# Gated cross-attention followed by a quantised gated SiLU feed-forward block

A Trainium2 kernel in raw Bass, and a series of changes to it. Each change is traced through the code, then its result is given.

The kernel walks over `NG` groups of 512 rows, and each of the five engines runs its own copy of the group loop. In the first phase rows are normalised, split into high and low 16-bit parts, projected to queries, keys and values, and passed through a softmax with its maximum; the gated residual goes to `out` through `xres`. The second phase reads those rows back into the two halves of `x2`, quantises them, forms the gate and up products in `spair`, spills `hb` to DRAM, and then reads it back and quantises it for the down projection and adds the residual. Only counting semaphores order the engines: an instruction or DMA can raise one when it completes, and `wait` holds a consumer, or a producer that reuses a buffer, until the count for its group is reached.

## The inputs

The reference program's inputs, by name, type and shape:

~~~text
x: float32 [32, 256, 512]
ctx_1024: float32 [32, 256, 512]
g_xattn: float32 [1]
g_ffn: float32 [1]
L0_xattn_Wq: float32 [512, 512]
L0_xattn_bq: float32 [512]
L0_xattn_Wk: float32 [512, 512]
L0_xattn_bk: float32 [512]
L0_xattn_Wv: float32 [512, 512]
L0_xattn_bv: float32 [512]
L0_xattn_Wo: float32 [512, 512]
L0_xattn_bo: float32 [512]
L0_ffn_clip_x: float32 [1]
L0_ffn_clip_down: float32 [1]
L0_ffn_w_gate: float32 [1408, 512]
L0_ffn_w_up: float32 [1408, 512]
L0_ffn_w_down: float32 [512, 1408]
~~~

## The kernel

This version passes the check below. Parts that the changes do not touch are left out, as marked.

~~~python
from contextlib import ExitStack
import concourse.bass as bass
from concourse import mybir
F32 = mybir.dt.float32
F16 = mybir.dt.float16
BF16 = mybir.dt.bfloat16
ALU = mybir.AluOpType
ACT = mybir.ActivationFunctionType
AX_X = mybir.AxisListType.X
RMAX = bass.bass_isa.ReduceOp.max
P = 128
WS = 16.0
QMAX = 127.0
MAGIC = 1.5 * 2.0 ** 23
EPS = 1e-5
HIST = ("hi", "lo")
def gated_block_kernel(nc, x, ctx, g_xattn, g_ffn, Wq, bq, Wk, bk, Wv, bv, Wo, bo,
                       clip_x, clip_down, w_gate, w_up, w_down, out):
    B, S, D = x.shape
    I = w_gate.shape[0]
    H = 16
    DK = D // H
    G = 2 * S
    NG = B * S // G
    NT = G // P
    KC = D // P
    HPC = P // DK
    IC = I // P
    KH = S // P
    NU = H * 2 // 2
    NGR = NU // 2
    assert G == 512 and KC == 4 and NT == 4 and I % P == 0 and KH == 2
    SC = WS * WS
    STK = 6 * HPC * 16
    xg = x.rearrange("b s d -> (b s) d").rearrange("(g t p) d -> g p t d", t=NT, p=P)
    cg = ctx.rearrange("b s d -> (b s) d").rearrange("(g t p) d -> g p t d", t=NT, p=P)
    og = out.rearrange("b s d -> (b s) d").rearrange("(g t p) d -> g p t d", t=NT, p=P)
    h_dram = nc.dram_tensor("h_spill", [NG, P, IC * G], F32, kind="Internal").ap()
    es = ExitStack()
    with es:
        sem_names = {}
        def sem(name):
            return es.enter_context(nc.semaphore(name))
        def alloc(stack, name, shape, dt):
            return stack.enter_context(nc.sbuf_tensor(name, shape, dt))
        id32 = alloc(es, "id32", [P, P], F32)
        id16 = alloc(es, "id16", [P, P], F16)
        idb = alloc(es, "idb", [P, P], BF16)
        ones32 = alloc(es, "ones32", [P, P], F32)
# ... lines 50 to 53 left out
        def col(k):
            return small[:, k:k + 1]
        (GX, GF, CX, CD, TGX, TGX256, TGF, M1, M1A, SIGX, SIGD, SX, INVX, M2, M2A, SH, INVH,
         CDN, EX, ED, EX1, ED1, S1, S2) = range(24)
# ... lines 58 to 103 left out
        diag = alloc(p2, "diag", [P, KC, P], F32)
        csb = alloc(p2, "csb", [P, D], F32)
        amaxh = alloc(p2, "amaxh", [P, NG], F32)
        x2 = alloc(p2, "x2", [P, 2, NT, D], F32)
        xq = alloc(p2, "xq", [P, NT, D], BF16)
        xqT = alloc(p2, "xqT", [P, 2, KC, G], BF16)
        sil = alloc(p2, "sil", [P, 2, G], F32)
        hb = alloc(p2, "hb", [P, 2, IC * G], F32)
        hq = alloc(p2, "hq", [P, 2, IC * G], BF16)
        y = alloc(p2, "y", [P, 2, NT, D], F32)
        p2.close()
        pbs = [es.enter_context(nc.psum_tensor(f"bank{n}", [P, 512], F32)) for n in range(4, 8)]
        spair = [es.enter_context(nc.psum_tensor(f"spair{n}", [P, 2, 512], F32)) for n in range(2)]
        obank = pbs[0]
        pj = pbs[1:4]
        waits_passed = sem("waits_passed")
        ident_zero = sem("ident_zero")
        ident_ready = sem("ident_ready")
        small_in = sem("small_in")
        bias_in = sem("bias_in")
        tanh_done = sem("tanh_done")
        const_done = sem("const_done")
        stack_ready = sem("stack_ready")
        w_in = sem("w_in")
        w_hi = sem("w_hi")
        w_lo = sem("w_lo")
        w_turned = sem("w_turned")
        w_ready = sem("w_ready")
        x_in = sem("x_in")
        c_in = sem("c_in")
        x_stats = sem("x_stats")
# ... lines 135 to 151 left out
        max_mm = sem("max_mm")
        max_done = sem("max_done")
        mT_mm = sem("mT_mm")
        mT_ready = sem("mT_ready")
# ... lines 156 to 159 left out
        recip_done = sem("recip_done")
        norm_done = sem("norm_done")
        o_hi = sem("o_hi")
        o_lo = sem("o_lo")
        v_mm = sem("v_mm")
        v_ready = sem("v_ready")
        o_mm = sem("o_mm")
        res_in = sem("res_in")
        res_bias = sem("res_bias")
# ... lines 169 to 171 left out
        x1_mv = sem("x1_mv")
        x1_rstd = sem("x1_rstd")
        x1_dev = sem("x1_dev")
        x1_max = sem("x1_max")
# ... lines 176 to 191 left out
        sc_step = sem("sc_step")
        f_in = [sem(f"f_in{n}") for n in range(2)]
        f_norm = sem("f_norm")
        f_round = sem("f_round")
        f_top = sem("f_top")
        f_int = sem("f_int")
        f_turned = sem("f_turned")
        f_ready = sem("f_ready")
        gu_mm = sem("gu_mm")
        silu_done = sem("silu_done")
        h_done = sem("h_done")
        h_max = sem("h_max")
        h_out = [sem(f"h_out{n}") for n in range(2)]
        m2_part = sem("m2_part")
        m2_all = sem("m2_all")
        h_in = [sem(f"h_in{n}") for n in range(2)]
        r_in = [sem(f"r_in{n}") for n in range(2)]
        hr_done = sem("hr_done")
        ht_done = sem("ht_done")
        hq_ready = sem("hq_ready")
        d_mm = sem("d_mm")
        y_scaled = sem("y_scaled")
        y_ready = sem("y_ready")
        y_out = [sem(f"y_out{n}") for n in range(2)]
        def wait(eng, sem, value, alone=False):
            if isinstance(value, int):
                if value > 0:
                    eng.wait_ge(sem, value)
                return
            eng.wait_ge(sem, value)
            if alone:
                eng.sem_inc(waits_passed, 1)
        block = es.enter_context(nc.Block())
        w_nat = [w.rearrange("(t p) d -> p t d", p=P) for w in (Wq, Wk, Wv, Wo)]
        ffn_nat = [w_gate.rearrange("(t p) d -> p t d", p=P), w_up.rearrange("(t p) d -> p t d", p=P),
                   w_down.rearrange("(t p) d -> p t d", p=P)]
        ffn_half = [0, 1, 0]
        def ffn_view(m):
            nt = IC if m < 2 else KC
            return (hb[:, ffn_half[m], :].rearrange("p (t d) -> p t d", t=nt),
                    hq[:, ffn_half[m], :].rearrange("p (t d) -> p t d", t=nt), nt)
        @block.sync
        def _(sp):
            sp.dma_start(small[:, GX:GX + 1], g_xattn.partition_broadcast(P)).then_inc(small_in, 16)
            sp.dma_start(small[:, GF:GF + 1], g_ffn.partition_broadcast(P)).then_inc(small_in, 16)
            sp.dma_start(small[:, CX:CX + 1], clip_x.partition_broadcast(P)).then_inc(small_in, 16)
            sp.dma_start(small[:, CD:CD + 1], clip_down.partition_broadcast(P)).then_inc(small_in, 16)
# ... lines 239 to 246 left out
            def load_x(n):
                wait(sp, x_hi, n, alone=True)
                wait(sp, x_lo, n, alone=True)
                sp.dma_start(xbuf[:, :, :], xg[n]).then_inc(x_in, 16)
            def load_c(n):
                wait(sp, c_hi, n, alone=True)
                wait(sp, c_lo, n, alone=True)
                sp.dma_start(cbuf[:, :, :], cg[n]).then_inc(c_in, 16)
            def stack(i, j, c):
                wait(sp, qk_hi, i * 8 + 2 * c + 2, alone=True)
                wait(sp, qk_lo, i * 8 + 2 * c + 2, alone=True)
                if j is not None:
                    wait(sp, s_mm, j * NU + 4 * c + 4, alone=True)
                for j4 in range(HPC):
                    h = HPC * c + j4
                    rows = slice(DK * j4, DK * j4 + DK)
                    for src, w, dst, quad in ((qkh, 0, qst, 0), (qkh, 0, qst, 1), (qkl, 0, qst, 2),
                                              (qkh, 1, kst, 0), (qkl, 1, kst, 1), (qkh, 1, kst, 2)):
                        sp.dma_start(dst[DK * quad:DK * quad + DK, h, :], src[rows, c, w, :]).then_inc(stacked[c], 16)
            def mrow(i):
                wait(sp, mT_ready, i + 1, alone=True)
                sp.dma_start(qst[96:97, :, :].rearrange("o h (r q) -> o (h r) q", q=P),
                             mT[:, :]).then_inc(mrow_in, 16)
            def load_res(j):
                wait(sp, x1_stored, j * 16, alone=True)
                wait(sp, x1_dev, j * NT, alone=True)
                sp.dma_start(xres[:, :, :], xg[j]).then_inc(res_in, 16)
            def store_x1(j):
                wait(sp, x1_ready, j * NT + NT, alone=True)
                sp.dma_start(og[j], xres[:, :, :]).then_inc(x1_stored, 16)
            wait(sp, w_hi, 4)
            wait(sp, w_lo, 4)
# ... lines 279 to 289 left out
            def body(i, j, nxt):
                for c in range(KC):
                    stack(i, j, c)
                    if c == 1 and nxt is not None:
                        load_x(nxt)
                        load_c(nxt)
                store_x1(j)
                mrow(i)
                load_res(j + 1)
            with sp.Fori(1, NG - 2) as i:
                body(i, i - 1, i + 2)
            body(NG - 2, NG - 3, None)
            body(NG - 1, NG - 2, None)
            store_x1(NG - 1)
            wait(sp, x1_stored, NG * 16)
            sp.drain().then_inc(phase1, 1)
            wait(sp, phase1, 5)
            for m in range(3):
                if m == 2:
                    wait(sp, fw_round, IC)
                    wait(sp, fw_top, 1)
                sp.dma_start(ffn_view(m)[0], ffn_nat[m]).then_inc(fw_in, 16)
                wait(sp, fw_in, 16 * (m + 1))
            def store_h(n, par):
                wait(sp, h_done, (n + 1) * IC, alone=True)
                sp.dma_start(h_dram[n], hb[:, par, :]).then_inc(h_out[par], 16)
            sp.dma_start(x2[:, 0, :, :], og[0]).then_inc(f_in[0], 16)
            sp.dma_start(x2[:, 1, :, :], og[1]).then_inc(f_in[1], 16)
            with sp.Fori(0, NG // 2 - 1) as i:
                for par in range(2):
                    wait(sp, f_top, 2 * i + par + 1, alone=True)
                    sp.dma_start(x2[:, par, :, :], og[2 * i + (par + 2)]).then_inc(f_in[par], 16)
                    store_h(2 * i + par, par)
            store_h(NG - 2, 0)
            store_h(NG - 1, 1)
            wait(sp, h_out[0], 16 * (NG // 2))
            wait(sp, h_out[1], 16 * (NG // 2))
            wait(sp, h_max, NG)
            wait(sp, f_top, NG)
            for par in range(2):
                sp.dma_start(hb[:, par, :], h_dram[par]).then_inc(h_in[par], 16)
                sp.dma_start(x2[:, par, :, :], og[par]).then_inc(r_in[par], 16)
            def store_y(n, r, par):
                wait(sp, y_ready, (n + 1) * NT, alone=True)
                sp.dma_start(og[n], y[:, par, :, :]).then_inc(y_out[par], 16)
            with sp.Fori(0, NG // 2 - 1) as i:
                for par in range(2):
                    wait(sp, ht_done, 2 * i + par + 1, alone=True)
                    sp.dma_start(hb[:, par, :], h_dram[2 * i + (par + 2)]).then_inc(h_in[par], 16)
                    store_y(2 * i + par, i, par)
                    sp.dma_start(x2[:, par, :, :], og[2 * i + (par + 2)]).then_inc(r_in[par], 16)
            store_y(NG - 2, NG // 2 - 1, 0)
            store_y(NG - 1, NG // 2 - 1, 1)
            wait(sp, y_out[0], 16 * (NG // 2))
            wait(sp, y_out[1], 16 * (NG // 2))
        @block.gpsimd
        def _(pool):
# ... lines 347 to 350 left out
            for t in (id32, id16, idb):
                pool.affine_select(out=t[:, :], in_=t[:, :], compare_op=ALU.not_equal, fill=1.0, base=0,
                                   pattern=[[-1, P]], channel_multiplier=1).then_inc(ident_ready, 1)
            def low_parts(n):
                wait(pool, x_hi, n + 1)
                wait(pool, turned, n * 8)
                pool.tensor_tensor(xl[:, :, :], xbuf[:, :, :], xh[:, :, :], ALU.subtract).then_inc(x_lo, 1)
                wait(pool, c_hi, n + 1)
                pool.tensor_tensor(cl[:, :, :], cbuf[:, :, :], ch[:, :, :], ALU.subtract).then_inc(c_lo, 1)
            def root(n, which):
                src, dst, moments, done = ((mv, rstd, x_mv, x_rstd), (mv2, r2, x1_mv, x1_rstd))[which]
                wait(pool, moments, n * NT + NT, alone=True)
                pool.tensor_scalar(ve[:, which, :], src[:, :, 1], EPS, None, ALU.add).then_inc(var_eps[which], 1)
                wait(pool, root_exp[which], n + 1)
                a = [nw[:, which, k, :] for k in range(4)]
                r0 = rt[:, which, :]
                pool.tensor_tensor(a[0], r0, r0, ALU.mult).then_inc(newton[which], 1)
                wait(pool, newton[which], n * 3 + 1)
                pool.tensor_tensor(a[1], a[0], ve[:, which, :], ALU.mult).then_inc(newton[which], 1)
                wait(pool, newton[which], n * 3 + 2, alone=True)
                pool.tensor_scalar(a[2], a[1], -0.5, 1.5, ALU.mult, ALU.add).then_inc(newton[which], 1)
                wait(pool, newton[which], n * 3 + 3)
                pool.tensor_tensor(dst[:, :], r0, a[2], ALU.mult).then_inc(done, 1)
            def x_rstds(n):
                root(n, 0)
            def o_low(j, g):
                c, b = g // 2, g % 2
                wait(pool, norm_done, j * NGR + g + 1)
                wait(pool, o_hi, j * NGR + g + 1)
                wait(pool, v_mm, j * NT + NT)
                pool.tensor_tensor(ol[:, c, b * S:b * S + S], o32[:, g % 2, :], oh[:, c, b * S:b * S + S],
                                   ALU.subtract).then_inc(o_lo, 1)
            def residual(j):
                wait(pool, res_in, j * 16 + 16)
                for t in range(NT):
                    pool.tensor_tensor(xres[:, t, :], xres[:, t, :], tgbo[:, :], ALU.add).then_inc(res_bias, 1)
            def x1_rstds(j):
                root(j, 1)
            pool.wait_ge(const_done, 5)
            x_rstds(0)
            low_parts(0)
            x_rstds(1)
            low_parts(1)
            def body(j, nxt):
                residual(j)
                if nxt is not None:
                    x_rstds(nxt)
                for g in range(NGR):
                    o_low(j, g)
                    if g == 2 and nxt is not None:
                        low_parts(nxt)
                x1_rstds(j)
            with pool.Fori(1, NG - 1) as i:
                body(i - 1, i + 1)
            body(NG - 2, None)
# ... lines 406 to 411 left out
            def add_res(n, r, par):
                wait(pool, r_in[par], r * 16 + 16)
                for t in range(NT):
                    wait(pool, y_scaled, n * NT + t + 1)
                    pool.tensor_tensor(y[:, par, t, :], y[:, par, t, :], x2[:, par, t, :], ALU.add).then_inc(y_ready, 1)
            with pool.Fori(0, NG // 2) as i:
                for par in range(2):
                    add_res(2 * i + par, i, par)
        @block.scalar
        def _(act):
# ... lines 422 to 430 left out
            def root(n, which):
                wait(act, var_eps[which], n + 1)
                act.activation(rt[:, which, :], ve[:, which, :], ACT.Ln).then_inc(root_ln[which], 1)
                wait(act, root_ln[which], n + 1)
                act.activation(rt[:, which, :], rt[:, which, :], ACT.Exp, scale=-0.5).then_inc(root_exp[which], 1)
            def high_parts(n):
                wait(act, c_in, n * 16 + 16)
                wait(act, turned, n * 8)
                act.activation(ch[:, :, :], cbuf[:, :, :], ACT.Copy).then_inc(c_hi, 1)
                wait(act, x_norm, n * NT + NT)
                act.activation(xh[:, :, :], xbuf[:, :, :], ACT.Copy).then_inc(x_hi, 1)
            def qk_high(i, g):
                c, w = g // 2, g % 2
                wait(act, qk_mm, i * 8 + g + 1)
                wait(act, stacked[c], i * STK)
                act.activation(qkh[:, c, w, :], pj[g % 3][:, :], ACT.Identity,
                               bias=bqk[:, w, c:c + 1]).then_inc(qk_hi, 1)
            def exps(j, u):
                wait(act, s_mm, j * NU + u + 1)
                wait(act, pv_mm, j * NGR + u // 2 - 1 + 2)
                act.activation(pr[:, u % 4, :, :, :].rearrange("p a b q -> p (a b q)"),
                               spair[u % 2][:, :, :].rearrange("p a q -> p (a q)"), ACT.Exp,
                               scale=1.0 / (SC * float(DK) ** 0.5)).then_inc(exp_done, 1)
            def o_high(j, g):
                c, b = g // 2, g % 2
                wait(act, norm_done, j * NGR + g + 1)
                wait(act, v_mm, j * NT + NT)
                act.activation(oh[:, c, b * S:b * S + S], o32[:, g % 2, :], ACT.Copy).then_inc(o_hi, 1)
            def mT_copy(i):
                wait(act, mT_mm, i + 1)
                wait(act, mrow_in, i * 16)
                act.activation(mT[:, :], obank[0:H * 2 * KH, 0:P], ACT.Copy, scale=-1.0 / SC).then_inc(mT_ready, 1)
            act.wait_ge(const_done, 5)
            root(0, 0)
            high_parts(0)
            for g in range(8):
                qk_high(0, g)
            root(1, 0)
            high_parts(1)
            mT_copy(0)
            def body(i, j, nxt):
                if i is not None:
# ... lines 473 to 477 left out
                if i is not None:
                    qk_high(i, 1)
                for g in range(NGR - 1):
                    exps(j, 2 * g + 2)
                    exps(j, 2 * g + 3)
# ... lines 483 to 485 left out
                    if g == 2 and nxt is not None:
                        high_parts(nxt)
                o_high(j, NGR - 1)
                if i is not None:
                    mT_copy(i)
                root(j, 1)
            with act.Fori(1, NG - 1) as i:
                body(i, i - 1, i + 1)
            body(NG - 1, NG - 2, None)
# ... lines 495 to 502 left out
            def silu(n, par, t):
                k = par * IC + t
                wait(act, gu_mm, n * 2 * IC + 2 * t + 1)
                wait(act, h_done, n * IC + t - 1)
                act.activation(sil[:, k % 2, :], spair[k % 2][:, 0, :], ACT.Silu,
                               scale=gsc[:, 0, t:t + 1]).then_inc(silu_done, 1)
# ... lines 509 to 511 left out
            for t in range(IC):
                silu(1, 1, t)
            with act.Fori(1, NG // 2) as i:
                for par in range(2):
                    for t in range(IC):
                        silu(2 * i + par, par, t)
            act.wait_ge(sc_step, 6)
            with act.Fori(0, NG // 2) as i:
                for par in range(2):
                    wait(act, h_in[par], i * 16 + 16)
# ... lines 522 to 524 left out
        def _(dve):
# ... lines 526 to 553 left out
            def x_prep_stats(n):
                wait(dve, x_in, n * 16 + 16)
                wait(dve, x_rstd, n)
                for t in range(NT):
                    dve.bn_stats(bst[:, t, :], xbuf[:, t, :]).then_inc(x_stats, 1)
                wait(dve, x_norm, n * NT, alone=True)
                for t in range(NT):
                    wait(dve, x_stats, n * NT + t + 1, alone=True)
                    dve.bn_aggr(mv[:, t, :], bst[:, t, :]).then_inc(x_mv, 1)
            def x_prep_norm(n):
                wait(dve, x_rstd, n + 1)
                wait(dve, x_mv, n * NT + NT)
                for t in range(NT):
                    dve.tensor_scalar(xbuf[:, t, :], xbuf[:, t, :], mv[:, t, 0:1], rstd[:, t:t + 1],
                                      ALU.subtract, ALU.mult).then_inc(x_norm, 1)
            def turn_copy(n, k, dst, bank):
                wait(dve, turned, n * 8 + k + 1)
                dve.tensor_copy(dst[:, k % 4, :, :].rearrange("p a e -> p (a e)"),
                                pj[bank][:, :].bitcast(F16)).then_inc(xT_ready, 1)
            def qk_low(i, g):
                c, w = g // 2, g % 2
                wait(dve, qk_hi, i * 8 + g + 1)
                dve.scalar_tensor_tensor(out=qkl[:, c, w, :], in0=pj[g % 3][:, :], scalar=bqk[:, w, c:c + 1],
                                         in1=qkh[:, c, w, :], op0=ALU.add, op1=ALU.subtract).then_inc(qk_lo, 1)
            def v_copy(i, t):
                wait(dve, v_mm, i * NT + t + 1)
                dve.scalar_tensor_tensor(out=v[:, t, :], in0=pj[(2 + t) % 3][:, :], scalar=1.0 / WS,
                                         in1=bvb[:, :], op0=ALU.mult, op1=ALU.add).then_inc(v_ready, 1)
            def norm(j, g):
                wait(dve, pv_mm, j * NGR + g + 1 + 2)
                if g >= 2:
                    wait(dve, o_hi, j * NGR + g - 1)
                    wait(dve, o_lo, j * NGR + g - 1)
                dve.reciprocal(rs[:, g % 2, :], obank[:, S:2 * S]).then_inc(recip_done, 1)
                wait(dve, recip_done, j * NGR + g + 1)
                dve.tensor_tensor(o32[:, g % 2, :], obank[:, 0:S], rs[:, g % 2, :], ALU.mult).then_inc(norm_done, 1)
            def key_max(i, u):
                c, b, half = u // 4, (u // 2) % 2, u % 2
                h = HPC * c + 2 * half
                wait(dve, max_mm, i * NU + u + 1)
                dve.tensor_reduce(mx[:, h:h + 2, b, :], spair[u % 2][:, :, :].rearrange("p a (q k) -> p a q k", q=KH),
                                  AX_X, ALU.max).then_inc(max_done, 1)
            def x1_tile(j, t):
                wait(dve, o_mm, j * NT + t + 1)
                wait(dve, res_bias, j * NT + t + 1)
                dve.scalar_tensor_tensor(out=xres[:, t, :], in0=pj[(t) % 3][:, :],
                                         scalar=small[:, TGX256:TGX256 + 1], in1=xres[:, t, :],
                                         op0=ALU.mult, op1=ALU.add).then_inc(x1_ready, 1)
            def x1_measure(j):
                for t in range(NT):
                    wait(dve, x1_ready, j * NT + t + 1)
                    dve.bn_stats(bst2[:, t, :], xres[:, t, :]).then_inc(x1_stats, 1)
                for t in range(NT):
                    wait(dve, x1_stats, j * NT + t + 1, alone=True)
                    dve.bn_aggr(mv2[:, t, :], bst2[:, t, :]).then_inc(x1_mv, 1)
            def x1_spread(j):
                wait(dve, x1_rstd, j + 1)
                wait(dve, x1_mv, j * NT + NT)
                for t in range(NT):
                    dve.tensor_scalar(ndev[:, t, :], xres[:, t, :], mv2[:, t, 0:1], r2[:, t:t + 1],
                                      ALU.subtract, ALU.mult).then_inc(x1_dev, 1)
                at = bass.ds(j * NT, NT)
                dve.tensor_copy(mean2[:, at], mv2[:, :, 0])
                dve.tensor_copy(rstd2[:, at], r2[:, :])
                wait(dve, x1_dev, j * NT + NT)
                dve.tensor_reduce(amax2[:, at], ndev[:, :, :], AX_X, ALU.max,
                                  apply_absolute_value=True).then_inc(x1_max, 1)
            def prep_turns(n, first):
                for k in range(8):
                    turn_copy(n, k, xT if k < 4 else cT, (first + k) % 3)
# ... lines 624 to 640 left out
            def body(i, j, nxt):
                if i is not None:
# ... lines 643 to 645 left out
                    qk_low(i, 1)
                for g in range(NGR - 1):
                    if g == 1 and nxt is not None:
                        x_prep_norm(nxt)
# ... lines 650 to 652 left out
                if i is not None:
                    key_max(i, 0)
                    key_max(i, 1)
                norm(j, NGR - 1)
                for t in range(NT):
                    if i is not None:
# ... lines 659 to 669 left out
                x1_spread(j)
            with dve.Fori(1, NG - 1) as i:
                body(i, i - 1, i + 1)
            body(NG - 1, NG - 2, None)
# ... lines 674 to 713 left out
            def f_quant(n, r, par):
                wait(dve, f_in[par], r * 16 + 16)
                for t in range(NT):
                    at = bass.ds(n * NT + t, 1)
                    dve.tensor_scalar(x2[:, par, t, :], x2[:, par, t, :], mean2[:, at], rstd2[:, at],
                                      ALU.subtract, ALU.mult).then_inc(f_norm, 1)
                wait(dve, f_norm, n * NT + NT)
                dve.tensor_scalar(x2[:, par, :, :], x2[:, par, :, :], small[:, INVX:INVX + 1], MAGIC,
                                  ALU.mult, ALU.add).then_inc(f_round, 1)
                wait(dve, f_round, n + 1)
                wait(dve, f_turned, n * 2)
                dve.tensor_scalar(xq[:, :, :], x2[:, par, :, :], MAGIC, QMAX, ALU.subtract, ALU.min).then_inc(f_top, 1)
                wait(dve, f_top, n + 1)
                dve.tensor_scalar(xq[:, :, :], xq[:, :, :], -QMAX - 1.0, None, ALU.max).then_inc(f_int, 1)
            def f_copy(n, par):
                for s in range(2):
                    wait(dve, f_turned, n * 2 + s + 1)
                    dve.tensor_copy(xqT[:, par, 2 * s:2 * s + 2, :].rearrange("p a e -> p (a e)"),
                                    pj[s][:, :].bitcast(BF16)).then_inc(f_ready, 1)
            def h_tile(n, par, t):
                k = par * IC + t
                wait(dve, silu_done, n * IC + t + 1)
                wait(dve, gu_mm, n * 2 * IC + 2 * t + 2)
                dve.scalar_tensor_tensor(out=hb[:, par, t * G:t * G + G], in0=spair[k % 2][:, 1, :],
                                         scalar=gsc[:, 1, t:t + 1], in1=sil[:, k % 2, :],
                                         op0=ALU.mult, op1=ALU.mult).then_inc(h_done, 1)
            def h_measure(n, par):
                wait(dve, h_done, n * IC + IC)
                dve.tensor_reduce(amaxh[:, bass.ds(n, 1)], hb[:, par, :], AX_X, ALU.max,
                                  apply_absolute_value=True).then_inc(h_max, 1)
            def group(n, par, r, nxt):
                wait(dve, h_out[par], r * 16)
                for t in range(IC):
                    h_tile(n, par, t)
                    if t == 3 and nxt:
                        f_quant(*nxt)
                    if t == 8 and nxt:
                        f_copy(nxt[0], nxt[2])
                h_measure(n, par)
# ... lines 753 to 755 left out
            group(1, 1, 0, (2, 1, 0))
            with dve.Fori(1, NG // 2 - 1) as i:
                group(2 * i, 0, i, (2 * i + 1, i, 1))
                group(2 * i + 1, 1, i, (2 * i + 2, i + 1, 0))
# ... lines 760 to 769 left out
            dve.tensor_scalar(csb[:, :], csb[:, :], small[:, SH:SH + 1], small[:, TGF:TGF + 1],
                              ALU.mult, ALU.mult).then_inc(sc_step, 1)
            def h_quant(n, r, par):
                wait(dve, hr_done, n + 1)
                wait(dve, d_mm, (n - 1) * NT)
                dve.tensor_scalar(hq[:, par, :], hb[:, par, :], MAGIC, QMAX, ALU.subtract, ALU.min).then_inc(ht_done, 1)
                wait(dve, ht_done, n + 1)
                dve.tensor_scalar(hq[:, par, :], hq[:, par, :], -QMAX - 1.0, None, ALU.max).then_inc(hq_ready, 1)
            def y_tile(n, r, par, t):
                wait(dve, d_mm, n * NT + t + 1)
                wait(dve, y_out[par], r * 16)
                dve.tensor_tensor(y[:, par, t, :], pbs[t][:, :], csb[:, :], ALU.mult).then_inc(y_scaled, 1)
            dve.wait_ge(sc_step, 6)
            h_quant(0, 0, 0)
            h_quant(1, 0, 1)
            for t in range(NT):
                y_tile(0, 0, 0, t)
            h_quant(2, 1, 0)
            for t in range(NT):
                y_tile(1, 0, 1, t)
            with dve.Fori(1, NG // 2 - 1) as i:
                h_quant(2 * i + 1, i, 1)
                for t in range(NT):
                    y_tile(2 * i, i, 0, t)
                h_quant(2 * i + 2, i + 1, 0)
                for t in range(NT):
                    y_tile(2 * i + 1, i, 1, t)
            h_quant(NG - 1, NG // 2 - 1, 1)
            for t in range(NT):
                y_tile(NG - 2, NG // 2 - 1, 0, t)
            for t in range(NT):
                y_tile(NG - 1, NG // 2 - 1, 1, t)
        @block.tensor
        def _(pe):
            pe.wait_ge(ident_ready, 3)
            pe.wait_ge(stack_ready, 6)
            pe.sem_inc(pv_mm, 2)
            for m in range(4):
                pe.wait_ge(w_hi, m + 1)
                pe.wait_ge(w_lo, m + 1)
                for k in range(KC):
                    u = 4 * m + k
                    wait(pe, w_ready, u - 2)
                    dst = pj[u % 3][:, :].bitcast(F16)
                    for s, src in enumerate((ch, cl)):
# ... lines 815 to 834 left out
            def three(dst, pairs):
                n = len(pairs)
                for k, (a, b) in enumerate(pairs):
                    pe.matmul(dst, a[0], b[0], start=(k == 0), stop=False)
                    pe.matmul(dst, a[0], b[1], start=False, stop=False)
                    last = pe.matmul(dst, a[1], b[0], start=False, stop=(k == n - 1))
                return last
            def qk(i, g):
                c, w = g // 2, g % 2
                src = (xT, cT)[w]
                if g == 0:
                    wait(pe, xT_ready, i * 8 + 8)
                if g >= 3:
                    wait(pe, qk_lo, i * 8 + g - 2)
                three(pj[g % 3][:, :],
                      [([wT[w][:, k, s, c * P:c * P + P] for s in range(2)], [src[:, k, s, :] for s in range(2)])
                       for k in range(KC)]).then_inc(qk_mm, 1)
            def vproj(i, t):
                if t < 3:
                    wait(pe, qk_lo, i * 8 + 6 + t)
                else:
                    wait(pe, v_ready, i * NT + 1)
                three(pj[(2 + t) % 3][:, :],
                      [([cT[:, k, s, t * P:t * P + P] for s in range(2)], [wT[2][:, k, s, :] for s in range(2)])
                       for k in range(KC)]).then_inc(v_mm, 1)
            def oproj(j, t, i):
                if t == 0:
                    wait(pe, o_hi, j * NGR + NGR)
                    wait(pe, o_lo, j * NGR + NGR)
                if t < 3 and i is not None:
                    wait(pe, v_ready, i * NT + 2 + t)
# ... lines 866 to 869 left out
                three(pj[t % 3][:, :],
                      [([w_[:, k, t * P:t * P + P] for w_ in (oh, ol)], [wT[3][:, k, s, :] for s in range(2)])
                       for k in range(KC)]).then_inc(o_mm, 1)
            def max_unit(i, u):
                c, b, half = u // 4, (u // 2) % 2, u % 2
                if u % 4 == 0:
                    wait(pe, stacked[c], (i + 1) * STK)
                if u >= 2:
                    wait(pe, max_done, i * NU + u - 1)
                else:
                    wait(pe, exp_done, i * NU - 1 + u)
                for a in range(2):
                    h = HPC * c + 2 * half + a
                    for qh in range(KH):
                        last = pe.matmul(spair[u % 2][:, a, qh * S:qh * S + S],
                                         qst[0:96, h, b * S + qh * P:b * S + qh * P + P],
                                         kst[0:96, h, b * S:b * S + S], start=True, stop=True)
                last.then_inc(max_mm, 1)
            def turn_max(i):
                wait(pe, max_done, i * NU + NU, alone=True)
                wait(pe, norm_done, i * NGR, alone=True)
                pe.transpose(obank[0:H * 2 * KH, 0:P], mx[:, :, :, :].rearrange("p h b q -> p (h b q)"),
                             id32[:, :]).then_inc(mT_mm, 1)
            def score(j, u):
                c, b, half = u // 4, (u // 2) % 2, u % 2
                if u == 0:
                    wait(pe, mrow_in, j * 16 + 16)
                if u >= 2:
                    wait(pe, exp_done, j * NU + u - 1)
                else:
                    wait(pe, max_done, j * NU + 15 + u)
                for a in range(2):
                    h = HPC * c + 2 * half + a
                    for kh in range(KH):
                        last = pe.matmul(spair[u % 2][:, a, kh * S:kh * S + S],
                                         kst[:, h, b * S + kh * P:b * S + kh * P + P],
                                         qst[:, h, b * S:b * S + S], start=True, stop=True)
                last.then_inc(s_mm, 1)
            def pv(j, g):
                c, b = g // 2, g % 2
                wait(pe, exp_done, j * NU + 2 * g + 2, alone=True)
                if g == 0:
                    wait(pe, v_ready, j * NT + NT, alone=True)
                    wait(pe, mT_ready, j + 1, alone=True)
                else:
                    wait(pe, norm_done, j * NGR + g, alone=True)
                for ones in (False, True):
                    for kh in range(KH):
                        for a in range(HPC):
                            h = HPC * c + a
                            at = S if ones else 0
                            last = pe.matmul(obank[DK * a:DK * a + DK, at:at + S],
# ... lines 922 to 925 left out
            def turns(n, ks, prev):
                for k in ks:
                    if k < 3:
                        wait(pe, prev[0], prev[1] + k)
                    else:
                        wait(pe, xT_ready, n * 8 + k - 2)
                    turn(n, k, (1 + k) % 3)
# ... lines 933 to 947 left out
            def body(i, j, nxt):
# ... lines 949 to 952 left out
                if i is not None:
                    qk(i, 1)
                for g in range(NGR - 1):
                    score(j, 2 * g + 2)
                    pv(j, g)
# ... lines 958 to 960 left out
                if i is not None:
                    max_unit(i, 0)
                    max_unit(i, 1)
                pv(j, NGR - 1)
                for t in range(NT):
                    if i is not None:
# ... lines 967 to 978 left out
                if nxt is not None:
                    turns(nxt, range(4, 8), None)
            with pe.Fori(1, NG - 1) as i:
                body(i, i - 1, i + 1)
            body(NG - 1, NG - 2, None)
# ... lines 984 to 1002 left out
            def f_turn(n):
                wait(pe, f_int, n + 1)
                wait(pe, f_ready, n * 2)
                for s in range(2):
                    dst = pj[s][:, :].bitcast(BF16)
                    for k in range(2):
                        for t in range(NT):
                            last = pe.transpose(dst[:, k * G + t * P:k * G + t * P + P],
                                                xq[:, t, (2 * s + k) * P:(2 * s + k) * P + P], idb[:, :])
                    last.then_inc(f_turned, 1)
            def gate_up(n, par, t):
                k = par * IC + t
                if t == 0:
                    wait(pe, f_ready, n * 2 + 2)
                wait(pe, silu_done, n * IC + t - 1)
                for s, w in enumerate((wgT, wuT)):
                    if s == 1:
                        wait(pe, h_done, n * IC + t - 1)
                    for kc in range(KC):
                        last = pe.matmul(spair[k % 2][:, s, :], w[:, kc, t * P:t * P + P], xqT[:, par, kc, :],
                                         start=(kc == 0), stop=(kc == KC - 1))
                    last.then_inc(gu_mm, 1)
            def group(n, par, nxt):
                for t in range(IC):
                    gate_up(n, par, t)
                    if t == 6 and nxt is not None:
                        f_turn(nxt)
            f_turn(0)
            group(0, 0, 1)
            group(1, 1, 2)
            with pe.Fori(1, NG // 2 - 1) as i:
                group(2 * i, 0, 2 * i + 1)
                group(2 * i + 1, 1, 2 * i + 2)
            group(NG - 2, 0, NG - 1)
            group(NG - 1, 1, None)
            def down(n, par):
                wait(pe, hq_ready, n + 1)
                for t in range(NT):
                    wait(pe, y_scaled, (n - 1) * NT + t + 1)
                    for kc in range(IC):
                        last = pe.matmul(pbs[t][:, :], hq[:, par, kc * G + t * P:kc * G + t * P + P], wdT[:, kc, :],
                                         start=(kc == 0), stop=(kc == IC - 1))
                    last.then_inc(d_mm, 1)
            down(0, 0)
            down(1, 1)
            with pe.Fori(1, NG // 2) as i:
                down(2 * i, 0)
                down(2 * i + 1, 1)
_INS = ['x', 'ctx_1024', 'g_xattn', 'g_ffn', 'L0_xattn_Wq', 'L0_xattn_bq', 'L0_xattn_Wk', 'L0_xattn_bk',
        'L0_xattn_Wv', 'L0_xattn_bv', 'L0_xattn_Wo', 'L0_xattn_bo', 'L0_ffn_clip_x', 'L0_ffn_clip_down',
        'L0_ffn_w_gate', 'L0_ffn_w_up', 'L0_ffn_w_down']
def kernel(**inputs):
    import numpy as _np
    import concourse.bacc as _bacc
    from concourse import mybir as _mybir
# ... lines 1058 to 1060 left out
    for name in _INS:
        a = _np.ascontiguousarray(inputs[name])
        arrays[f"in_{name}_dram"] = a
        args.append(nc.dram_tensor(f"in_{name}_dram", a.shape, _mybir.dt.from_np(a.dtype), kind="ExternalInput").ap())
    shape = _np.shape(inputs['x'])
    out = nc.dram_tensor("out_0_dram", shape, _mybir.dt.float32, kind="ExternalOutput").ap()
# ... lines 1067 to 1070 left out
~~~

## The check

Each version is built for the chip and then run in the instruction-level simulator with its race detector on. The run must end, and the outputs must be finite and agree with the reference within bounds. A version can fail by a data race (a PSUM bank conflict among them), a semaphore race, a deadlock, NaN or inf, wrong values, a read of memory that it has not written, or a refusal by the build. The simulator fills memory that was never written with NaN and refuses most reads of bytes that still belong to an earlier tile.

## Change 1, to the kernel above

~~~diff
--- before.py
+++ after.py
@@ -3,6 +3,7 @@
 from concourse import mybir
 F32 = mybir.dt.float32
 F16 = mybir.dt.float16
+I32 = mybir.dt.int32
 BF16 = mybir.dt.bfloat16
 ALU = mybir.AluOpType
 ACT = mybir.ActivationFunctionType
@@ -13,6 +14,8 @@
 QMAX = 127.0
 MAGIC = 1.5 * 2.0 ** 23
 EPS = 1e-5
+NEWTON = 3
+RSQRT_BITS = 1597463007.0
 HIST = ("hi", "lo")
 def gated_block_kernel(nc, x, ctx, g_xattn, g_ffn, Wq, bq, Wk, bk, Wv, bv, Wo, bo,
                        clip_x, clip_down, w_gate, w_up, w_down, out):
@@ -31,7 +34,7 @@
     NGR = NU // 2
     assert G == 512 and KC == 4 and NT == 4 and I % P == 0 and KH == 2
     SC = WS * WS
-    STK = 6 * HPC * 16
+    STK = 3 * HPC * 16
     xg = x.rearrange("b s d -> (b s) d").rearrange("(g t p) d -> g p t d", t=NT, p=P)
     cg = ctx.rearrange("b s d -> (b s) d").rearrange("(g t p) d -> g p t d", t=NT, p=P)
     og = out.rearrange("b s d -> (b s) d").rearrange("(g t p) d -> g p t d", t=NT, p=P)
~~~

The change halves `STK`, the per-group count that waits on `stacked[c]` are scaled by, and adds the constants `I32`, `NEWTON` and `RSQRT_BITS`. Two things are to be checked: whether `max_unit` reads `qst` and `kst` only after every copy that `stack` issues for that group has landed, and whether `qk_high` overwrites `qkh` only after the previous group's copies have read it.

`stack` issues six copies for each of `HPC` = 4 heads, and each raises `stacked[c]` by 16, so one group adds 384. `STK` is now 3 * 4 * 16 = 192. `max_unit(0, 0)` waits for `(i + 1) * STK` = 192 on `stacked[0]`. No wait stands between the 24 copies, so all can be in flight. The Trainium skill, page "DMA: Bandwidth & Descriptors", states that a DMA's engines finish independently and that a later DMA's increments can fill an earlier one's count. The 192 can therefore come from the first twelve copies or partly from the other twelve. Even in issue order it covers only heads 0 and 1, while `max_unit(0, 1)` reads heads 2 and 3 with no new wait.

`qk_high` with i = 1 waits for `i * STK` = 192 of 384 and then rewrites `qkh`, which copies of group 0 may still be reading. That second fault is met later: the scalar engine first runs `mT_copy(0)`, which needs `turn_max(0)`, which needs all 16 `max_done` of group 0. The wait in `max_unit` on `stacked[0]` is ambiguous first.

Verdict: it fails with a semaphore race.

Result: the version failed with a semaphore race.

~~~text
SemaphoreRace: PE (I-3702) waits for semaphore $136 stacked0 >= 192, which can be met by SP (I-83) (incremented it to 16), SP (I-84) (incremented it to 32), SP (I-85) (incremented it to 48), SP (I-86) (incremented it to 64), SP (I-87) (incremented it to 80), SP (I-88) (incremented it to 96), SP (I-89) (incremented it to 112), SP (I-90) (incremented it to 128), SP (I-91) (incremented it to 144), SP (I-92) (incremented it to 160), SP (I-93) (incremented it to 176), SP (I-94) (incremented it to 192) and also by SP (I-95) (incremented it to 208), SP (I-96) (incremented it to 224), SP (I-97) (incremented it to 240), SP (I-98) (incremented it to 256), SP (I-99) (incremented it to 272), SP (I-100) (incremented it to 288), SP (I-101) (incremented it to 304), SP (I-102) (incremented it to 320), SP (I-103) (incremented it to 336), SP (I-104) (incremented it to 352), SP (I-105) (incremented it to 368), SP (I-106) (incremented it to 384): on hardware the wait may pass after either.
~~~

## Change 2, to the kernel above

~~~diff
--- before.py
+++ after.py
@@ -14,6 +14,14 @@
 MAGIC = 1.5 * 2.0 ** 23
 EPS = 1e-5
 HIST = ("hi", "lo")
+def wait(eng, sem, value, alone=False):
+    if isinstance(value, int):
+        if value > 0:
+            eng.wait_ge(sem, value)
+        return
+    if alone:
+        eng.wait_ge(sem, 1)
+    eng.wait_ge(sem, value)
 def gated_block_kernel(nc, x, ctx, g_xattn, g_ffn, Wq, bq, Wk, bk, Wv, bv, Wo, bo,
                        clip_x, clip_down, w_gate, w_up, w_down, out):
     B, S, D = x.shape
@@ -116,7 +124,6 @@
         spair = [es.enter_context(nc.psum_tensor(f"spair{n}", [P, 2, 512], F32)) for n in range(2)]
         obank = pbs[0]
         pj = pbs[1:4]
-        waits_passed = sem("waits_passed")
         ident_zero = sem("ident_zero")
         ident_ready = sem("ident_ready")
         small_in = sem("small_in")
@@ -213,14 +220,6 @@
         y_scaled = sem("y_scaled")
         y_ready = sem("y_ready")
         y_out = [sem(f"y_out{n}") for n in range(2)]
-        def wait(eng, sem, value, alone=False):
-            if isinstance(value, int):
-                if value > 0:
-                    eng.wait_ge(sem, value)
-                return
-            eng.wait_ge(sem, value)
-            if alone:
-                eng.sem_inc(waits_passed, 1)
         block = es.enter_context(nc.Block())
         w_nat = [w.rearrange("(t p) d -> p t d", p=P) for w in (Wq, Wk, Wv, Wo)]
         ffn_nat = [w_gate.rearrange("(t p) d -> p t d", p=P), w_up.rearrange("(t p) d -> p t d", p=P),
@@ -310,6 +309,9 @@
                     wait(sp, fw_top, 1)
                 sp.dma_start(ffn_view(m)[0], ffn_nat[m]).then_inc(fw_in, 16)
                 wait(sp, fw_in, 16 * (m + 1))
+            def load_f(n, par, r):
+                wait(sp, f_norm, n * NT - NT, alone=True)
+                sp.dma_start(x2[:, par, :, :], og[n]).then_inc(f_in[par], 16)
             def store_h(n, par):
                 wait(sp, h_done, (n + 1) * IC, alone=True)
                 sp.dma_start(h_dram[n], hb[:, par, :]).then_inc(h_out[par], 16)
@@ -317,7 +319,7 @@
             sp.dma_start(x2[:, 1, :, :], og[1]).then_inc(f_in[1], 16)
             with sp.Fori(0, NG // 2 - 1) as i:
                 for par in range(2):
-                    wait(sp, f_top, 2 * i + par + 1, alone=True)
+                    wait(sp, f_norm, (2 * i + par + 1) * NT, alone=True)
                     sp.dma_start(x2[:, par, :, :], og[2 * i + (par + 2)]).then_inc(f_in[par], 16)
                     store_h(2 * i + par, par)
             store_h(NG - 2, 0)
@@ -325,7 +327,7 @@
             wait(sp, h_out[0], 16 * (NG // 2))
             wait(sp, h_out[1], 16 * (NG // 2))
             wait(sp, h_max, NG)
-            wait(sp, f_top, NG)
+            wait(sp, f_norm, NG * NT)
             for par in range(2):
                 sp.dma_start(hb[:, par, :], h_dram[par]).then_inc(h_in[par], 16)
                 sp.dma_start(x2[:, par, :, :], og[par]).then_inc(r_in[par], 16)
@@ -377,7 +379,7 @@
                 c, b = g // 2, g % 2
                 wait(pool, norm_done, j * NGR + g + 1)
                 wait(pool, o_hi, j * NGR + g + 1)
-                wait(pool, v_mm, j * NT + NT)
+                wait(pool, o_mm, j * NT)
                 pool.tensor_tensor(ol[:, c, b * S:b * S + S], o32[:, g % 2, :], oh[:, c, b * S:b * S + S],
                                    ALU.subtract).then_inc(o_lo, 1)
             def residual(j):
@@ -454,7 +456,7 @@
             def o_high(j, g):
                 c, b = g // 2, g % 2
                 wait(act, norm_done, j * NGR + g + 1)
-                wait(act, v_mm, j * NT + NT)
+                wait(act, o_mm, j * NT)
                 act.activation(oh[:, c, b * S:b * S + S], o32[:, g % 2, :], ACT.Copy).then_inc(o_hi, 1)
             def mT_copy(i):
                 wait(act, mT_mm, i + 1)
@@ -600,6 +602,7 @@
                                          scalar=small[:, TGX256:TGX256 + 1], in1=xres[:, t, :],
                                          op0=ALU.mult, op1=ALU.add).then_inc(x1_ready, 1)
             def x1_measure(j):
+                wait(dve, x1_rstd, j)
                 for t in range(NT):
                     wait(dve, x1_ready, j * NT + t + 1)
                     dve.bn_stats(bst2[:, t, :], xres[:, t, :]).then_inc(x1_stats, 1)
~~~

The change rewrites `wait` without `waits_passed`, gates `x2` reloads on `f_norm` and `o_high` and `o_low` on `o_mm`, adds an `x1_rstd` wait and defines `load_f`. Two things are to be checked: whether `o_mm` at `j * NT` means `oproj` has finished reading `oh` and `ol`, and whether `f_norm` at its new counts means `f_quant` has finished with that half of `x2`.

`oproj` reads `oh` and `ol` and raises `o_mm` once per tile, on its last matmul, so `j * NT` counts all four tiles of group j - 1. That place holds.

`f_quant` raises `f_norm` four times, then rewrites `x2` in place under `f_round` and reads it again under `f_top`. `f_norm` at `(2 * i + par + 1) * NT` covers only the first pass, so the reload can overlap the `f_round` write. This is a fault, but it lies behind `wait(sp, phase1, 5)`.

The attention loop breaks before that. For a register value with `alone=True`, `wait` now issues `eng.wait_ge(sem, 1)` first. `load_res(j + 1)` passes `x1_stored`, which `store_x1` raises by 16 from a DMA. In iteration i = 1 only `store_x1(0)` has raised it. By the Trainium skill, page "DMA: Bandwidth & Descriptors", only the full 16 means that all data landed, so a wait for 1 can pass part-way through that store. On a chip the next wait, for 16, would still hold the load; this first break offends only the check's rule.

Verdict: it fails with a semaphore race.

Result: the version failed with a semaphore race.

~~~text
SemaphoreRace: SP (I-375) waits for semaphore $157 x1_stored >= 1, which can be met part-way through SP (I-367) (incremented it to 16): on hardware the wait may pass before all of it has landed.
~~~

## Change 3, to the kernel above

~~~diff
--- before.py
+++ after.py
@@ -116,7 +116,6 @@
         spair = [es.enter_context(nc.psum_tensor(f"spair{n}", [P, 2, 512], F32)) for n in range(2)]
         obank = pbs[0]
         pj = pbs[1:4]
-        waits_passed = sem("waits_passed")
         ident_zero = sem("ident_zero")
         ident_ready = sem("ident_ready")
         small_in = sem("small_in")
@@ -218,9 +217,9 @@
                 if value > 0:
                     eng.wait_ge(sem, value)
                 return
+            if alone:
+                eng.wait_ge(ident_ready, 3)
             eng.wait_ge(sem, value)
-            if alone:
-                eng.sem_inc(waits_passed, 1)
         block = es.enter_context(nc.Block())
         w_nat = [w.rearrange("(t p) d -> p t d", p=P) for w in (Wq, Wk, Wv, Wo)]
         ffn_nat = [w_gate.rearrange("(t p) d -> p t d", p=P), w_up.rearrange("(t p) d -> p t d", p=P),
@@ -310,6 +309,9 @@
                     wait(sp, fw_top, 1)
                 sp.dma_start(ffn_view(m)[0], ffn_nat[m]).then_inc(fw_in, 16)
                 wait(sp, fw_in, 16 * (m + 1))
+            def load_f(n, par, r):
+                wait(sp, f_norm, n * NT - NT, alone=True)
+                sp.dma_start(x2[:, par, :, :], og[n]).then_inc(f_in[par], 16)
             def store_h(n, par):
                 wait(sp, h_done, (n + 1) * IC, alone=True)
                 sp.dma_start(h_dram[n], hb[:, par, :]).then_inc(h_out[par], 16)
@@ -325,7 +327,7 @@
             wait(sp, h_out[0], 16 * (NG // 2))
             wait(sp, h_out[1], 16 * (NG // 2))
             wait(sp, h_max, NG)
-            wait(sp, f_top, NG)
+            wait(sp, f_norm, NG * NT)
             for par in range(2):
                 sp.dma_start(hb[:, par, :], h_dram[par]).then_inc(h_in[par], 16)
                 sp.dma_start(x2[:, par, :, :], og[par]).then_inc(r_in[par], 16)
@@ -784,19 +786,13 @@
             h_quant(1, 0, 1)
             for t in range(NT):
                 y_tile(0, 0, 0, t)
-            h_quant(2, 1, 0)
-            for t in range(NT):
-                y_tile(1, 0, 1, t)
-            with dve.Fori(1, NG // 2 - 1) as i:
+            with dve.Fori(1, NG // 2) as i:
+                h_quant(2 * i, i, 0)
+                for t in range(NT):
+                    y_tile(2 * i - 1, i - 1, 1, t)
                 h_quant(2 * i + 1, i, 1)
                 for t in range(NT):
                     y_tile(2 * i, i, 0, t)
-                h_quant(2 * i + 2, i + 1, 0)
-                for t in range(NT):
-                    y_tile(2 * i + 1, i, 1, t)
-            h_quant(NG - 1, NG // 2 - 1, 1)
-            for t in range(NT):
-                y_tile(NG - 2, NG // 2 - 1, 0, t)
             for t in range(NT):
                 y_tile(NG - 1, NG // 2 - 1, 1, t)
         @block.tensor
~~~

The change replaces the `waits_passed` increment with an `ident_ready` wait, defines `load_f`, makes the last `f_top` wait an `f_norm` wait, and rerolls the vector engine's down-projection loop. Two things are to be checked: whether every use of `x2` by `f_quant` has ended before the residual loads refill it, and whether the rerolled loop keeps each `h_quant` and `y_tile` call in order with matching arguments.

In `f_quant` the last instruction that touches `x2` carries `.then_inc(f_top, 1)`; `f_norm` at `NG * NT` covers only the normalising passes. The line above, `wait(sp, h_max, NG)`, covers the rest. The last `h_measure` waits for `h_done` at `NG * IC`, the last `h_tile` for `gu_mm` at `NG * 2 * IC`, and `gate_up` of group NG - 1 for `f_ready` at `2 * NG`. `f_copy` waits for `f_turned`, `f_turn` for `f_int` at `NG`, and the `f_int` instruction for `f_top` at `NG`. Both halves are free before the residual loads. The loop's reloads keep their `f_top` wait, and `load_f` is never called.

The old order after `y_tile(0, 0, 0, t)` is `h_quant(2, 1, 0)`, tiles of 1, `h_quant(3, 1, 1)`, tiles of 2, and so on. The new trip i gives `h_quant` 2i, tiles of 2i - 1 with r = i - 1, `h_quant` 2i + 1, tiles of 2i. Trip `NG // 2 - 1` ends with the tiles of NG - 2, and the tiles of NG - 1 follow. Every call keeps its n, r and par.

No printed line waits on `waits_passed`, and `ident_ready` stays at 3 once the pool engine's opening selects finish, so its wait blocks nothing later.

Verdict: it passes the check.

Result: the version passed the check.

## Change 4, to the kernel above

~~~diff
--- before.py
+++ after.py
@@ -116,7 +116,6 @@
         spair = [es.enter_context(nc.psum_tensor(f"spair{n}", [P, 2, 512], F32)) for n in range(2)]
         obank = pbs[0]
         pj = pbs[1:4]
-        waits_passed = sem("waits_passed")
         ident_zero = sem("ident_zero")
         ident_ready = sem("ident_ready")
         small_in = sem("small_in")
@@ -218,9 +217,9 @@
                 if value > 0:
                     eng.wait_ge(sem, value)
                 return
+            if alone:
+                eng.wait_ge(ident_ready, 3)
             eng.wait_ge(sem, value)
-            if alone:
-                eng.sem_inc(waits_passed, 1)
         block = es.enter_context(nc.Block())
         w_nat = [w.rearrange("(t p) d -> p t d", p=P) for w in (Wq, Wk, Wv, Wo)]
         ffn_nat = [w_gate.rearrange("(t p) d -> p t d", p=P), w_up.rearrange("(t p) d -> p t d", p=P),
@@ -377,7 +376,7 @@
                 c, b = g // 2, g % 2
                 wait(pool, norm_done, j * NGR + g + 1)
                 wait(pool, o_hi, j * NGR + g + 1)
-                wait(pool, v_mm, j * NT + NT)
+                wait(pool, o_mm, j * NT)
                 pool.tensor_tensor(ol[:, c, b * S:b * S + S], o32[:, g % 2, :], oh[:, c, b * S:b * S + S],
                                    ALU.subtract).then_inc(o_lo, 1)
             def residual(j):
~~~

The change replaces the `waits_passed` increment after each `alone=True` register wait with an `ident_ready` wait before it, and makes `o_low` wait on `o_mm` instead of `v_mm`. Two things are to be checked: whether `o_mm` at `j * NT` means `oproj` has finished reading the previous group's `ol`, and whether the `ident_ready` wait keeps every `alone=True` register wait in a form the build accepts.

`oproj` reads `ol` in matmuls and puts `.then_inc(o_mm, 1)` on the last one of each tile. With four tiles a group, `j * NT` counts every tile of groups 0 to j - 1. The Trainium skill, page "TensorE: Matmul & The Clock Gate", states that matmuls complete in program order, so that count covers every earlier read of `ol`. The wait closes no circle: `residual(j)`, ahead of `o_low` on the pool engine, waits for `load_res(j)`, which waits for `x1_stored` at `j * 16`. `store_x1(j - 1)` waits for `x1_ready` at `j * NT`, and `x1_tile(j - 1, 3)` for `o_mm` at `j * NT`.

`ident_ready` is raised by three `affine_select` calls at the pool engine's start, ahead of every register wait there, and no printed line lowers it. The new wait has the immediate value 3, and it still separates neighbouring register waits, as in `load_x`. The last register wait ahead of an instruction now stands directly before it, as `qk_high`'s wait on `stacked[c]` already does; before a DMA, the issuing sequencer holds it. Both lines that name `waits_passed` are gone together.

Verdict: it passes the check.

Result: the version passed the check.

## Change 5, on top of change 4

~~~diff
--- before.py
+++ after.py
@@ -376,7 +376,7 @@
                 c, b = g // 2, g % 2
                 wait(pool, norm_done, j * NGR + g + 1)
                 wait(pool, o_hi, j * NGR + g + 1)
-                wait(pool, o_mm, j * NT)
+                wait(pool, v_mm, j * NT + NT)
                 pool.tensor_tensor(ol[:, c, b * S:b * S + S], o32[:, g % 2, :], oh[:, c, b * S:b * S + S],
                                    ALU.subtract).then_inc(o_lo, 1)
             def residual(j):
~~~

The change makes `o_low` wait on `v_mm` at `j * NT + NT` in place of `o_mm` at `j * NT` before it writes `ol`. Two things are to be checked: whether that `v_mm` count means `oproj` has finished reading the previous group's `ol`, and whether the tensor engine can reach that count in every group without first needing the `o_lo` increments it gates.

`v_mm` counts `vproj` tiles, four a group, and `vproj` reads `cT` and `wT[2]`, not `ol`. The count alone says nothing about `oproj` of group j - 1, which the tensor engine issues after `vproj` of group j. The pool engine's `body` runs `residual(j)` before any `o_low(j, g)`, and `residual(j)` waits for `res_in` at `j * 16 + 16`. For j > 0, `load_res(j)` is issued only after `x1_stored` reaches `j * 16`, and `store_x1(j - 1)` only after `x1_ready` reaches `j * NT`. `x1_tile(j - 1, 3)` raises that last count after waiting for `o_mm` at `j * NT`. All four `oproj` tiles of group j - 1 have therefore ended before `o_low(j, 0)` writes `ol`.

`o_low` first waits for `o_hi` at `j * NGR + g + 1`, and the `o_high` instruction that raises it waits for `v_mm` at the same `j * NT + NT`. Once `o_hi` is met, the new wait is met too. `vproj` waits only on `qk_lo` and `v_ready`; their producers `qk_low` and `v_copy` wait on `qk_hi` and `v_mm`. None of these asks for `o_lo` of group j, so no circle forms.

Verdict: it passes the check.

Result: the version passed the check.

## Change 6, on top of change 3

~~~diff
--- before.py
+++ after.py
@@ -309,9 +309,6 @@
                     wait(sp, fw_top, 1)
                 sp.dma_start(ffn_view(m)[0], ffn_nat[m]).then_inc(fw_in, 16)
                 wait(sp, fw_in, 16 * (m + 1))
-            def load_f(n, par, r):
-                wait(sp, f_norm, n * NT - NT, alone=True)
-                sp.dma_start(x2[:, par, :, :], og[n]).then_inc(f_in[par], 16)
             def store_h(n, par):
                 wait(sp, h_done, (n + 1) * IC, alone=True)
                 sp.dma_start(h_dram[n], hb[:, par, :]).then_inc(h_out[par], 16)
@@ -327,7 +324,7 @@
             wait(sp, h_out[0], 16 * (NG // 2))
             wait(sp, h_out[1], 16 * (NG // 2))
             wait(sp, h_max, NG)
-            wait(sp, f_norm, NG * NT)
+            wait(sp, f_top, NG)
             for par in range(2):
                 sp.dma_start(hb[:, par, :], h_dram[par]).then_inc(h_in[par], 16)
                 sp.dma_start(x2[:, par, :, :], og[par]).then_inc(r_in[par], 16)
@@ -602,6 +599,7 @@
                                          scalar=small[:, TGX256:TGX256 + 1], in1=xres[:, t, :],
                                          op0=ALU.mult, op1=ALU.add).then_inc(x1_ready, 1)
             def x1_measure(j):
+                wait(dve, x1_rstd, j)
                 for t in range(NT):
                     wait(dve, x1_ready, j * NT + t + 1)
                     dve.bn_stats(bst2[:, t, :], xres[:, t, :]).then_inc(x1_stats, 1)
~~~

The change deletes `load_f`, returns the wait before the residual loads to `f_top` at `NG`, and adds an `x1_rstd` wait at the start of `x1_measure`. Two things are to be checked: whether `f_top` at `NG` means `f_quant` has finished with both halves of `x2`, and whether `x1_rstd` reaches `j` without depending on work the vector engine issues after that wait.

`f_quant` normalises a half of `x2` in four passes, rewrites it under `f_round`, then reads it into `xq` with the instruction that raises `f_top`. That instruction waits for `f_round` at `n + 1`, and the one after it touches only `xq`. `f_top` rises once per group, so `NG` includes group NG - 2, the last user of half 0, and group NG - 1, the last user of half 1. The residual loads find both halves free. The deleted `load_f` had no caller.

`x1_rstd` rises once per group, at the end of `root(n, 1)` on the pool engine, so `j` asks for the roots of groups 0 to j - 1. `root(j - 1, 1)` needs `x1_mv` at `j * NT`, raised by `x1_measure(j - 1)`, which the vector engine has already issued. `x1_spread(j - 1)`, in the previous `body`, also waits for `x1_rstd` at `(j - 1) + 1` = `j` on that engine. The new wait is thus already met when `x1_measure(j)` reaches it, and for j = 0 it asks for 0.

Verdict: it passes the check.

Result: the version passed the check.

## Change 7, on top of change 6

~~~diff
--- before.py
+++ after.py
@@ -599,7 +599,6 @@
                                          scalar=small[:, TGX256:TGX256 + 1], in1=xres[:, t, :],
                                          op0=ALU.mult, op1=ALU.add).then_inc(x1_ready, 1)
             def x1_measure(j):
-                wait(dve, x1_rstd, j)
                 for t in range(NT):
                     wait(dve, x1_ready, j * NT + t + 1)
                     dve.bn_stats(bst2[:, t, :], xres[:, t, :]).then_inc(x1_stats, 1)
@@ -880,8 +879,8 @@
                                          kst[0:96, h, b * S:b * S + S], start=True, stop=True)
                 last.then_inc(max_mm, 1)
             def turn_max(i):
-                wait(pe, max_done, i * NU + NU, alone=True)
-                wait(pe, norm_done, i * NGR, alone=True)
+                wait(pe, max_done, i * NU + NU)
+                wait(pe, norm_done, i * NGR)
                 pe.transpose(obank[0:H * 2 * KH, 0:P], mx[:, :, :, :].rearrange("p h b q -> p (h b q)"),
                              id32[:, :]).then_inc(mT_mm, 1)
             def score(j, u):
~~~

The change deletes the `x1_rstd` wait from `x1_measure` and drops `alone=True` from the two waits in `turn_max`. Two things are to be checked: whether `mv2` is overwritten only after `root` has read the previous group's moments, and whether the back-to-back register waits on `max_done` and `norm_done` can both be encoded and enforced ahead of the transpose into `obank`.

`mv2` is written by `bn_aggr` in `x1_measure` and read on the pool engine by the first instruction of `root(n, 1)`, which raises `var_eps[1]`. The scalar engine's `root` waits for that count, the pool engine then waits for `root_exp[1]`, and after the Newton steps it raises `x1_rstd`. `x1_spread(j - 1)` waits for `x1_rstd` at `j` and closes the vector engine's `body` for group j - 1. `x1_measure(j)` follows in the next one, so `root` has read the old moments before `bn_aggr` replaces them. The vector engine's own reads of `mv2` in `x1_spread` stand ahead of the `bn_stats` instructions of `x1_measure(j)`, and each `bn_aggr` waits for their `x1_stats` count, which covers those reads.

`turn_max` still calls `eng.wait_ge` twice: `max_done` at `i * NU + NU` for all 16 writes of `mx`, and `norm_done` at `i * NGR` for the last read of `obank` in group i - 1. `f_turn` already issues two adjacent register waits, on `f_int` and `f_ready`, before a `pe.transpose`. The dropped `ident_ready` wait is covered by `pe.wait_ge(ident_ready, 3)` at the tensor engine's start.

Verdict: it passes the check.

Result: the version passed the check.
